# Pre-norm transformer block: rotary sliding-window attention and ternary-weight GELU feed-forward

A Trainium2 kernel in raw Bass, and a series of changes to it. Each change is traced through the code, then its result is given.

The kernel normalises `x`, transposes it through PSUM, and splits most fp32 matmul operands into a high and a low F32R part. For each head and chunk the tensor engine projects q or k, the vector and gpsimd engines apply the rotary tables, and a loop of `STEPS` steps computes windowed scores, softmax, transposed probabilities and the weighted v, while most projections of v and of the output are slipped in by `fills`. Output products are added into `xres`, normalised again, and run through a two-layer feed-forward whose weights are reduced to -1, 0 and 1. Eight PSUM banks (`PR`, `SC`, `PT`, `OT`, `VO`) are shared by several users in turn. Each engine runs its own program in order, and only counted semaphores order one engine against another.

## The inputs

The reference program's inputs, by name, type and shape:

~~~text
L0_attn_hidden_states: float32 [1, 1024, 256]
L0_attn_wq: float32 [256, 2048]
L0_attn_wk: float32 [256, 2048]
L0_attn_wv: float32 [256, 2048]
L0_attn_wo: float32 [2048, 256]
L0_ffn_w1: float32 [1024, 256]
L0_ffn_b1: float32 [1024]
L0_ffn_w2: float32 [256, 1024]
L0_ffn_b2: float32 [256]
~~~

## The kernel

This version passes the check below.

~~~python
from contextlib import ExitStack
import concourse.bass as bass
from concourse import mybir
P = 128
ALU = mybir.AluOpType
ACT = mybir.ActivationFunctionType
AX = mybir.AxisListType
F32 = mybir.dt.float32
F32R = mybir.dt.float32r
BIG = 3.4028234663852886e38
def preln_block_kernel(nc, x, wq, wk, wv, wo, w1t, b1, w2t, b2, cos_t, sin_t, in_prev, mask_t, ident, out):
    T, D = x.shape
    HD = P
    HEADS = wq.shape[1] // HD
    PAIRS = HEADS // 2
    NT = T // P
    KD = D // P
    F = w1t.shape[1]
    NF = F // P
    HALF = T // 2
    SCALE = float(HD) ** -0.5
    EPS_LN = 1e-5
    EPS_Q = 1e-8
    NW = D * F
    CHUNKS = 4 * HEADS
    STEPS = 4 * HEADS
    assert T == 1024 and D == 256 and F == 1024
    with ExitStack() as ctx:
        def sb(name, shape, dt=F32):
            return ctx.enter_context(nc.sbuf_tensor(name, shape, dt))
        def bank(name):
            return ctx.enter_context(nc.psum_tensor(name, [P, 512], F32))
        def sem(name):
            return ctx.enter_context(nc.semaphore(name))
        xres = sb("xres", [P, NT, D])
        xnorm = sb("xnorm", [P, NT, D])
        xT_hi = sb("xT_hi", [P, KD, T], F32R)
        xT_lo = sb("xT_lo", [P, KD, T], F32R)
        qk_raw = [sb(f"qk_raw{a}", [P, 2, KD, HD]) for a in range(2)]
        qk_hi = [sb(f"qk_hi{a}", [P, 2, KD, HD], F32R) for a in range(2)]
        qk_lo = [sb(f"qk_lo{a}", [P, 2, KD, HD], F32R) for a in range(2)]
        v_raw = sb("v_raw", [P, KD, 2 * HD])
        v_hi = sb("v_hi", [P, KD, 2 * HD], F32R)
        v_lo = sb("v_lo", [P, KD, 2 * HD], F32R)
        o_raw = sb("o_raw", [P, 2, D])
        o_hi = [sb(f"o_hi{i}", [P, 2, D], F32R) for i in range(2)]
        o_lo = [sb(f"o_lo{i}", [P, 2, D], F32R) for i in range(2)]
        turn = [sb(f"turn{i}", [P, 512]) for i in range(4)]
        by_sin = [sb(f"by_sin{i}", [P, 512]) for i in range(2)]
        swapped = [sb(f"swapped{i}", [P, 512]) for i in range(2)]
        cos_sb = sb("cos_sb", [P, T])
        sin_sb = sb("sin_sb", [P, T])
        in_prev_sb = sb("in_prev_sb", [P, P], mybir.dt.int32)
        mask_sb = sb("mask_sb", [P, 2, P])
        nothing = sb("nothing", [P, P])
        no_prev = sb("no_prev", [P, P])
        ident_sb = sb("ident_sb", [P, P])
        probs = [sb(f"probs{i}", [P, 2, P]) for i in range(2)]
        negmax = sb("negmax", [P, 2, 2])
        rowsum = sb("rowsum", [P, 2, 2])
        rinv = sb("rinv", [P, 2, 2])
        probsT = sb("probsT", [P, 2, 2, P])
        v_sb = sb("v_sb", [P, NT, 2 * HD])
        gT_hi = sb("gT_hi", [P, NF, T], F32R)
        gT_lo = sb("gT_lo", [P, NF, T], F32R)
        def rot_hi(head, w):
            return gT_hi[:, 2 * (head % 2) + w]
        def rot_lo(head, w):
            return gT_lo[:, 2 * (head % 2) + w]
        def oT_hi(head):
            return gT_hi[:, 4 + head % 4]
        def oT_lo(head):
            return gT_lo[:, 4 + head % 4]
        w1_raw = sb("w1_raw", [P, KD * F])
        w2_raw = sb("w2_raw", [P, NF * D])
        w1_sb = sb("w1_sb", [P, KD, F], F32R)
        w2_sb = sb("w2_sb", [P, NF, D], F32R)
        b1_sb = sb("b1_sb", [P, NF])
        b2_sb = sb("b2_sb", [P, D])
        stats = sb("stats", [P, NT, 6])
        mv = sb("mv", [P, NT, 2])
        rstd = sb("rstd", [P, NT])
        var_eps = sb("var_eps", [P, NT])
        minus_half = sb("minus_half", [P, NT])
        mean_ones = sb("mean_ones", [P, P])
        abs_sum = sb("abs_sum", [P, 2, 4])
        mean_abs = sb("mean_abs", [P, 2])
        thr = sb("thr", [P, 2, 2])
        final = xnorm
        PR = [bank(f"PR{i}") for i in range(2)]
        SC = [bank(f"SC{i}") for i in range(2)]
        PT = bank("PT")
        OT = bank("OT")
        VO = [bank(f"VO{i}") for i in range(2)]
        x_in = [sem(f"x_in{i}") for i in range(4)]
        sin_in = [sem(f"sin_in{i}") for i in range(2)]
        cos_in = [sem(f"cos_in{i}") for i in range(2)]
        mask_in = sem("mask_in")
        ident_in = sem("ident_in")
        bias_in = sem("bias_in")
        w12_in = sem("w12_in")
        qk_in = [sem(f"qk_in{a}") for a in range(2)]
        v_in = sem("v_in")
        o_in = sem("o_in")
        swap_in = [sem(f"swap_in{i}") for i in range(2)]
        consts_set = sem("consts_set")
        nothing_set = sem("nothing_set")
        no_prev_set = sem("no_prev_set")
        bn_done = sem("bn_done")
        aggr_done = sem("aggr_done")
        var_ready = sem("var_ready")
        rstd_ready = sem("rstd_ready")
        xn_ready = sem("xn_ready")
        xt_ready = sem("xt_ready")
        xt_hi_done = sem("xt_hi_done")
        xt_lo_done = sem("xt_lo_done")
        qkhi_done = sem("qkhi_done")
        qklo_done = sem("qklo_done")
        vhi_done = sem("vhi_done")
        vlo_done = sem("vlo_done")
        ohi_done = sem("ohi_done")
        olo_done = sem("olo_done")
        proj_done = sem("proj_done")
        cos_done = sem("cos_done")
        sin_done = sem("sin_done")
        rot_done = sem("rot_done")
        rothi_done = sem("rothi_done")
        rotlo_done = sem("rotlo_done")
        scores_done = sem("scores_done")
        merged = sem("merged")
        negmax_done = sem("negmax_done")
        exp_done = sem("exp_done")
        rinv_done = sem("rinv_done")
        scaled = sem("scaled")
        pt_done = sem("pt_done")
        pt_masked = sem("pt_masked")
        pv_done = sem("pv_done")
        othi_done = sem("othi_done")
        otlo_done = sem("otlo_done")
        v_done = sem("v_done")
        v_copied = sem("v_copied")
        wo_done = sem("wo_done")
        wo_added = sem("wo_added")
        abs_done = sem("abs_done")
        mean_done = sem("mean_done")
        mean_read = sem("mean_read")
        thr_done = sem("thr_done")
        below_done = sem("below_done")
        tern_done = sem("tern_done")
        h_done = sem("h_done")
        gelu_done = sem("gelu_done")
        ghi_done = [sem("ghi_dve"), sem("ghi_act")]
        glo_done = sem("glo_done")
        b2_added = sem("b2_added")
        y_done = sem("y_done")
        fin_done = sem("fin_done")
        out_done = sem("out_done")
        LP = STEPS - 8
        def step(n):
            if n < LP:
                return n // 4, n % 4
            s = n - LP
            return 2 * PAIRS - 2 + s // 2 % 2, 2 * (s // 4) + s % 2
        def chunk(m):
            if m < LP:
                return m // 4, m % 4
            s = m - LP
            return 2 * PAIRS - 2 + s // 2 % 2, 2 * (s // 4) + s % 2
        step_of = {step(n): n for n in range(STEPS)}
        chunk_of = {chunk(m): m for m in range(CHUNKS)}
        def fills(n):
            if n >= LP:
                e = 4 * PAIRS
                return ((("v", e - 3),), (("v", e - 2),), (("v", e - 1),), (("o", e - 8),), (("o", e - 7),),
                        (("o", e - 4), ("o", e - 3)), (("o", e - 6),), (("o", e - 5),))[n - LP]
            if n < 2:
                return (("v", n + 2),)
            p, s = n // 8, n % 8
            if s == 7:
                return (("v", 4 * p + 4),)
            if s < 3:
                return (("v", 4 * p + s + 1),) if p > 0 else ()
            return (("o", 4 * p + s - 7),) if p > 0 else ()
        in_banks = [("v", 0), ("v", 1)] + [f for n in range(STEPS) for f in fills(n)]
        in_banks += [("o", 4 * PAIRS - 2), ("o", 4 * PAIRS - 1)]
        o_at = {i: at for at, i in enumerate(i for kind, i in in_banks if kind == "o")}
        def before_in_bank(kind, i):
            at = in_banks.index((kind, i))
            earlier = [f for f in in_banks[:at] if f[1] % 2 == i % 2]
            return earlier[-1] if earlier else None
        def ot_bank(n):
            return VO[n % 2] if 2 <= n <= 5 else OT
        def half_of(c):
            return slice((c // 2) * HALF, (c // 2 + 1) * HALF)
        MEANS_AT = 20
        BELOW_AT = 25
        PIECES = 8
        def piece(k, i):
            w = (w1_raw, w2_raw)[k][:] if i is None else (w1_raw, w2_raw)[k][:, i * 512:(i + 1) * 512]
            d = (w1_sb, w2_sb)[k][:].rearrange("p a b -> p (a b)")[:, i * 512:(i + 1) * 512]
            return w, d
        hb = [PR[0], PR[1], SC[0], SC[1]]
        yb = [VO[0], VO[1], SC[0], SC[1], VO[0], VO[1], PT, OT]
        xt_banks = {(0, 0): SC, (0, 1): SC, (1, 0): PR, (1, 1): [PT, OT]}
        block = ctx.enter_context(nc.Block())
        @block.sync
        def _(sp):
            xv = x.rearrange("(t p) d -> p t d", p=P)
            ov = out.rearrange("(t p) d -> p t d", p=P)
            def load_head(head):
                a = head % 2
                for w, src in ((0, wq), (1, wk)):
                    s = src.rearrange("(k p) n -> p k n", p=P)
                    sp.dma_start(qk_raw[a][:, w], s[:, :, head * HD:(head + 1) * HD]).then_inc(qk_in[a], 16)
            def load_v(pair):
                s = wv.rearrange("(k p) n -> p k n", p=P)
                sp.dma_start(v_raw[:], s[:, :, pair * 2 * HD:(pair + 1) * 2 * HD]).then_inc(v_in, 16)
            def load_o(pair):
                s = wo[pair * 2 * HD:(pair + 1) * 2 * HD, :].rearrange("(a p) n -> p a n", p=P)
                sp.dma_start(o_raw[:], s).then_inc(o_in, 16)
            def load_table(half, table):
                hs = slice(half * HALF, (half + 1) * HALF)
                if table is cos_sb:
                    sp.dma_start(cos_sb[:, hs], cos_t[:, hs]).then_inc(cos_in[half], 16)
                else:
                    for to, fr in ((0, HD // 2), (HD // 2, 0)):
                        sp.dma_start(sin_sb[to:to + HD // 2, hs], sin_t[fr:fr + HD // 2, hs]).then_inc(sin_in[half], 16)
            def load_w12(i):
                if i < 4:
                    fs = slice(i * F // 4, (i + 1) * F // 4)
                    sp.dma_start(w1_raw[:].rearrange("p (k f) -> p k f", k=KD)[:, :, fs],
                                 w1t.rearrange("(k p) f -> p k f", p=P)[:, :, fs]).then_inc(w12_in, 16)
                else:
                    fs = slice((i - 4) * NF // 4, (i - 3) * NF // 4)
                    sp.dma_start(w2_raw[:].rearrange("p (f n) -> p f n", f=NF)[:, fs],
                                 w2t.rearrange("(f p) n -> p f n", p=P)[:, fs]).then_inc(w12_in, 16)
            def swap(m):
                sp.wait_ge(sin_done, m + 1)
                for to, fr in ((0, HD // 2), (HD // 2, 0)):
                    sp.dma_start(swapped[m % 2][to:to + HD // 2, :],
                                 by_sin[m % 2][fr:fr + HD // 2, :]).then_inc(swap_in[m % 2], 16)
            for i in range(2):
                sp.dma_start(xres[:, 2 * i:2 * i + 2], xv[:, 2 * i:2 * i + 2]).then_inc(x_in[i], 16)
            load_head(0)
            sp.dma_start(ident_sb[:], ident).then_inc(ident_in, 16)
            for i in range(2, 4):
                sp.dma_start(xres[:, 2 * i:2 * i + 2], xv[:, 2 * i:2 * i + 2]).then_inc(x_in[i], 16)
            load_table(0, sin_sb)
            load_v(0)
            load_table(0, cos_sb)
            load_table(1, sin_sb)
            load_head(1)
            load_table(1, cos_sb)
            sp.dma_start(in_prev_sb[:], in_prev).then_inc(mask_in, 16)
            sp.dma_start(mask_sb[:].rearrange("p b q -> p (b q)"), mask_t).then_inc(mask_in, 16)
            swap(0)
            swap(1)
            sp.wait_ge(qklo_done, 1)
            load_head(2)
            swap(2)
            swap(3)
            sp.wait_ge(vlo_done, 1)
            load_v(1)
            sp.wait_ge(qklo_done, 2)
            load_head(3)
            load_o(0)
            for n in range(STEPS - 4):
                p, s = n // 8, n % 8
                swap(n + 4)
                if 1 <= n <= 8:
                    load_w12(n - 1)
                if n == 10:
                    sp.dma_start(b1_sb[:], b1).then_inc(bias_in, 16)
                    sp.dma_start(b2_sb[:], b2.rearrange("(a d) -> a d", a=1).broadcast_to([P, D])).then_inc(bias_in, 16)
                if s == 3 and p < PAIRS - 2:
                    sp.wait_ge(qklo_done, 2 * p + 3)
                    load_head(2 * p + 4)
                if s == 7 and p < PAIRS - 2:
                    sp.wait_ge(qklo_done, 2 * p + 4)
                    load_head(2 * p + 5)
                if s == 5 and p < PAIRS - 2:
                    sp.wait_ge(vlo_done, p + 2)
                    load_v(p + 2)
                if s == 1 and p > 0:
                    sp.wait_ge(olo_done, p)
                    load_o(p)
            pieces = [(0, 2), (2, 4), (4, 6), (6, 7), (7, 8)]
            for t0, t1 in pieces:
                sp.wait_ge(fin_done, t1)
                sp.dma_start(ov[:, t0:t1], final[:, t0:t1]).then_inc(out_done, 16)
            sp.wait_ge(out_done, 16 * len(pieces))
        @block.tensor
        def _(pe):
            mm = nc.tensor.matmul
            def transpose_x(ln, half):
                banks = xt_banks[ln, half]
                if ln == 0 and half == 1:
                    pe.wait_ge(xt_lo_done, 2)
                if ln == 1 and half == 0:
                    pe.wait_ge(cos_done, CHUNKS)
                if ln == 1 and half == 1:
                    pe.wait_ge(pt_masked, STEPS)
                    pe.wait_ge(otlo_done, STEPS)
                for t in range(4):
                    pe.wait_ge(xn_ready, ln * NT + half * 4 + t + 1)
                    for kd in range(KD):
                        tr = nc.tensor.transpose(banks[kd][:, t * P:(t + 1) * P],
                                                 xnorm[:, half * 4 + t, kd * P:(kd + 1) * P], ident_sb[:])
                        if t == 3:
                            tr.then_inc(xt_ready, 1)
            def keep_warm(bank, products):
                for _ in range(products):
                    mm(bank[:, 0:P], mean_ones[:], mean_ones[:], start=True, stop=True)
            def bank_free(kind, i):
                user = before_in_bank(kind, i)
                if user is not None:
                    pe.wait_ge(*((v_copied, user[1] + 1) if user[0] == "v" else (wo_added, o_at[user[1]] + 1)))
            def project(m, split=None):
                head, c = chunk(m)
                a = head % 2
                if c == 0:
                    pe.wait_ge(qklo_done, head + 1)
                if m >= 2:
                    pe.wait_ge(cos_done, m - 1)
                n = 0
                for kd in range(KD):
                    if split is not None:
                        pe.wait_ge(xt_lo_done, split + kd + 1)
                    for wt, xt in ((qk_lo[a], xT_hi), (qk_hi[a], xT_lo), (qk_hi[a], xT_hi)):
                        last = mm(PR[m % 2][:], wt[:, c % 2, kd], xt[:, kd, half_of(c)],
                                  start=(n == 0), stop=(n == 3 * KD - 1))
                        n += 1
                last.then_inc(proj_done, 1)
            def project_v(v):
                p, c = v // 4, v % 4
                if c == 0:
                    pe.wait_ge(vlo_done, p + 1)
                if v in (4, 5):
                    pe.wait_ge(otlo_done, v + 1)
                bank_free("v", v)
                for i in range(2):
                    t = 2 * c + i
                    n = 0
                    for kd in range(KD):
                        for xt, wt in ((xT_hi, v_lo), (xT_lo, v_hi), (xT_hi, v_hi)):
                            last = mm(VO[v % 2][:, i * 256:(i + 1) * 256], xt[:, kd, t * P:(t + 1) * P], wt[:, kd],
                                      start=(n == 0), stop=(n == 3 * KD - 1))
                            n += 1
                last.then_inc(v_done, 1)
            def project_out(w):
                p, c = w // 4, w % 4
                if c == 0:
                    pe.wait_ge(olo_done, p + 1)
                pe.wait_ge(otlo_done, max(step_of[2 * p, c], step_of[2 * p + 1, c]) + 1)
                bank_free("o", w)
                for i in range(2):
                    t = 2 * c + i
                    n = 0
                    for a in range(2):
                        head = 2 * p + a
                        for ot, wt in ((oT_hi(head), o_lo[p % 2]), (oT_lo(head), o_hi[p % 2]), (oT_hi(head), o_hi[p % 2])):
                            last = mm(VO[w % 2][:, i * 256:(i + 1) * 256], ot[:, t * P:(t + 1) * P], wt[:, a],
                                      start=(n == 0), stop=(n == 5))
                            n += 1
                last.then_inc(wo_done, 1)
            def scores(n):
                head, j = step(n)
                if j % 2 == 0:
                    pe.wait_ge(rotlo_done, chunk_of[head, j + 1] + 1)
                if n >= 2:
                    pe.wait_ge(exp_done, 2 * n - 2)
                for i in range(2):
                    t = 2 * j + i
                    k0 = max(t - 1, 0)
                    o0 = i * 256 + (k0 - t + 1) * P
                    terms = ((rot_lo(head, 0), rot_hi(head, 1)), (rot_hi(head, 0), rot_lo(head, 1)),
                             (rot_hi(head, 0), rot_hi(head, 1)))
                    for p_, (q, k) in enumerate(terms):
                        last = mm(SC[n % 2][:, o0:(i + 1) * 256], q[:, t * P:(t + 1) * P], k[:, k0 * P:(t + 1) * P],
                                  start=(p_ == 0), stop=(p_ == 2))
                last.then_inc(scores_done, 1)
            def transpose_probs(n):
                pe.wait_ge(scaled, n + 1)
                if n > 0:
                    pe.wait_ge(pt_masked, n)
                if n == MEANS_AT:
                    pe.wait_ge(mean_read, 2)
                for i in range(2):
                    last = nc.tensor.transpose(PT[:, i * P:(i + 1) * P], probs[n % 2][:, i], ident_sb[:])
                last.then_inc(pt_done, 1)
            def weigh_v(n):
                head, j = step(n)
                a = head % 2
                pe.wait_ge(pt_masked, n + 1)
                pe.wait_ge(v_copied, 4 * (head // 2) + j + 1)
                if n in (2, 3):
                    bank_free("v", n + 2)
                elif n > 0:
                    pe.wait_ge(otlo_done, {4: 3, 5: 4, 6: 2}.get(n, n))
                for i in range(2):
                    t = 2 * j + i
                    b0 = 1 if t == 0 else 0
                    for b in range(b0, 2):
                        last = mm(ot_bank(n)[:, i * P:(i + 1) * P], v_sb[:, t - 1 + b, a * HD:(a + 1) * HD],
                                  probsT[:, i, b], start=(b == b0), stop=(b == 1))
                last.then_inc(pv_done, 1)
            def means_of_abs():
                pe.wait_ge(abs_done, 8)
                pe.wait_ge(pt_masked, MEANS_AT - 1)
                mm(PT[:, 256:264], mean_ones[:], abs_sum[:].rearrange("p k i -> p (k i)"),
                   start=True, stop=True).then_inc(mean_done, 1)
            def fill(n):
                for kind, i in fills(n):
                    (project_v if kind == "v" else project_out)(i)
            def ffn1(k):
                half, f = k // NF, k % NF
                if k == 0:
                    pe.wait_ge(tern_done, 4)
                if k in (2, 3):
                    pe.wait_ge(exp_done, 2 * STEPS)
                if k >= 4:
                    pe.wait_ge(glo_done, k - 3)
                if k in (10, 11):
                    pe.wait_ge(fin_done, k - 7)
                for kd in range(KD):
                    if f == 0:
                        pe.wait_ge(xt_lo_done, (2 + half) * KD + kd + 1)
                    for p_, xt in enumerate((xT_lo, xT_hi)):
                        last = mm(hb[k % 4][:], w1_sb[:, kd, f * P:(f + 1) * P],
                                  xt[:, kd, half * HALF:(half + 1) * HALF],
                                  start=(kd == 0 and p_ == 0), stop=(kd == KD - 1 and p_ == 1))
                last.then_inc(h_done, 1)
            def ffn2(g):
                tiles = (2 * g, 2 * g + 1)
                if g == 0:
                    pe.wait_ge(tern_done, 8)
                    pe.wait_ge(wo_added, 4 * PAIRS)
                if g == 2:
                    pe.wait_ge(fin_done, 2)
                if g == 3:
                    pe.wait_ge(xt_lo_done, 4 * KD)
                for f in range(NF):
                    if g % 2 == 0 or f == NF - 1:
                        pe.wait_ge(glo_done, (g // 2) * NF + f + 1)
                    for t in tiles:
                        for p_, gt in enumerate((gT_lo, gT_hi)):
                            last = mm(yb[t][:, 0:256], gt[:, f, t * P:(t + 1) * P], w2_sb[:, f],
                                      start=(f == 0 and p_ == 0), stop=(f == NF - 1 and p_ == 1))
                        if f == NF - 1:
                            last.then_inc(y_done, 1)
            pe.wait_ge(consts_set, 1)
            keep_warm(VO[0], 13)
            pe.wait_ge(ident_in, 16)
            transpose_x(0, 0)
            keep_warm(VO[0], 7)
            project(0, 0)
            project(1)
            project_v(0)
            project_v(1)
            transpose_x(0, 1)
            project(2, KD)
            for n in range(STEPS):
                scores(n)
                if n == 0:
                    project(3)
                    fill(0)
                if n == MEANS_AT:
                    means_of_abs()
                if n > 0:
                    transpose_probs(n - 1)
                if n + 4 < CHUNKS:
                    project(n + 4)
                if n == STEPS - 1:
                    transpose_x(1, 0)
                if n > 0:
                    fill(n)
                    weigh_v(n - 1)
            ffn1(0)
            ffn1(1)
            transpose_probs(STEPS - 1)
            ffn1(2)
            weigh_v(STEPS - 1)
            ffn1(3)
            project_out(4 * PAIRS - 2)
            ffn1(4)
            project_out(4 * PAIRS - 1)
            for k in range(5, NF):
                ffn1(k)
            ffn2(0)
            transpose_x(1, 1)
            ffn2(1)
            for k in range(NF, 2 * NF):
                ffn1(k)
            ffn2(2)
            ffn2(3)
        @block.scalar
        def _(act):
            copy = nc.scalar.copy
            def xt_hi(ln, half):
                banks = xt_banks[ln, half]
                for kd in range(KD):
                    act.wait_ge(xt_ready, ln * 4 + half * 2 + kd + 1)
                    copy(xT_hi[:, kd, half * HALF:(half + 1) * HALF], banks[kd][:]).then_inc(xt_hi_done, 1)
            def qkhi(head):
                a = head % 2
                act.wait_ge(qk_in[a], 32 * (head // 2 + 1))
                if head >= 2:
                    act.wait_ge(proj_done, 4 * (head - 1))
                copy(qk_hi[a][:], qk_raw[a][:]).then_inc(qkhi_done, 1)
            def vhi(pair):
                act.wait_ge(v_in, 16 * (pair + 1))
                if pair > 0:
                    act.wait_ge(v_done, 4 * pair)
                copy(v_hi[:], v_raw[:]).then_inc(vhi_done, 1)
            def ohi(pair):
                act.wait_ge(o_in, 16 * (pair + 1))
                if pair > 1:
                    act.wait_ge(wo_done, 4 * (pair - 1))
                copy(o_hi[pair % 2][:], o_raw[:]).then_inc(ohi_done, 1)
            def rothi(m):
                head, c = chunk(m)
                act.wait_ge(rot_done, m + 1)
                copy(rot_hi(head, c % 2)[:, half_of(c)], turn[m % 4][:]).then_inc(rothi_done, 1)
            def exps(n):
                act.wait_ge(negmax_done, n + 1)
                for i in range(2):
                    nc.scalar.activation(probs[n % 2][:, i], SC[n % 2][:, i * 256 + P:(i + 1) * 256], ACT.Exp,
                                         bias=negmax[:, n % 2, i:i + 1],
                                         accum_out=rowsum[:, n % 2, i:i + 1]).then_inc(exp_done, 1)
            def scale_probs(n):
                act.wait_ge(rinv_done, n + 1)
                for i in range(2):
                    last = nc.scalar.activation(probs[n % 2][:, i], probs[n % 2][:, i], ACT.Copy,
                                                scale=rinv[:, n % 2, i:i + 1])
                last.then_inc(scaled, 1)
            def copy_v(v):
                c = v % 4
                act.wait_ge(v_done, v + 1)
                copy(v_sb[:, 2 * c:2 * c + 2], VO[v % 2][:].rearrange("p (t n) -> p t n", t=2)).then_inc(v_copied, 1)
            def ot_hi(n):
                head, j = step(n)
                act.wait_ge(pv_done, n + 1)
                copy(oT_hi(head)[:, 2 * j * P:(2 * j + 2) * P], ot_bank(n)[:, 0:256]).then_inc(othi_done, 1)
            def abs_sums(i):
                act.wait_ge(w12_in, 16 * 8)
                raw, dest = piece(i // 4, i % 4)
                nc.scalar.activation(dest, raw, ACT.Abs,
                                     accum_out=abs_sum[:, i // 4, i % 4:i % 4 + 1]).then_inc(abs_done, 1)
            def gelu(k):
                act.wait_ge(h_done, k + 1)
                nc.scalar.activation(hb[k % 4][:], hb[k % 4][:], ACT.Gelu,
                                     bias=b1_sb[:, k % NF:k % NF + 1]).then_inc(gelu_done, 1)
            def ghi(k):
                hs = slice((k // NF) * HALF, (k // NF + 1) * HALF)
                act.wait_ge(gelu_done, k + 1)
                copy(gT_hi[:, k % NF, hs], hb[k % 4][:]).then_inc(ghi_done[1], 1)
            nc.scalar.preload_act_table(ACT.Exp)
            qkhi(0)
            xt_hi(0, 0)
            vhi(0)
            qkhi(1)
            copy_v(0)
            xt_hi(0, 1)
            rothi(0)
            rothi(1)
            copy_v(1)
            for n in range(STEPS):
                p, s = n // 8, n % 8
                if n >= 2:
                    ot_hi(n - 2)
                if n == STEPS - 1:
                    xt_hi(1, 0)
                exps(n)
                if n == STEPS - 1:
                    ot_hi(n - 1)
                    nc.scalar.preload_act_table(ACT.Gelu)
                if n > 0:
                    for kind, i in fills(n - 1):
                        if kind == "v":
                            copy_v(i)
                scale_probs(n)
                if n == 0:
                    rothi(2)
                if n + 3 < CHUNKS:
                    rothi(n + 3)
                if s == 1 and p < PAIRS - 1:
                    qkhi(2 * p + 2)
                if s == 3 and p < PAIRS - 1:
                    vhi(p + 1)
                if s == (4 if p == PAIRS - 2 else 5) and p < PAIRS - 1:
                    qkhi(2 * p + 3)
                if s == 7 and p < PAIRS - 1:
                    ohi(p)
                if s == 2 and p == PAIRS - 1:
                    ohi(p)
                if 10 <= n < 18:
                    abs_sums(n - 10)
            act.wait_ge(bias_in, 32)
            for k in range(2 * NF):
                gelu(k)
                if k == 1:
                    ot_hi(STEPS - 1)
                if k % 2 == 1:
                    ghi(k)
                if k == NF - 1:
                    xt_hi(1, 1)
        @block.vector
        def _(dve):
            tt = nc.vector.tensor_tensor
            def tile_stats(ln, t):
                if ln == 0:
                    dve.wait_ge(x_in[t // 2], 16)
                else:
                    dve.wait_ge(wo_added, max(o_at[4 * PAIRS - 8 + t // 2], o_at[4 * PAIRS - 4 + t // 2]) + 1)
                nc.vector.bn_stats(stats[:, t], xres[:, t]).then_inc(bn_done, 1)
            def moments(ln, half):
                hs = slice(half * 4, half * 4 + 4)
                for t in range(half * 4, half * 4 + 4):
                    dve.wait_ge(bn_done, ln * NT + t + 1)
                    nc.vector.bn_aggr(mv[:, t], stats[:, t]).then_inc(aggr_done, 1)
                dve.wait_ge(aggr_done, ln * NT + half * 4 + 4)
                nc.vector.tensor_scalar(var_eps[:, hs], mv[:, hs, 1], EPS_LN, None, ALU.add).then_inc(var_ready, 1)
            def normalise(ln, half):
                dve.wait_ge(rstd_ready, 2 * ln + half + 1)
                for t in range(half * 4, half * 4 + 4):
                    nc.vector.tensor_scalar(xnorm[:, t], xres[:, t], mv[:, t, 0:1], rstd[:, t:t + 1],
                                            ALU.subtract, ALU.mult).then_inc(xn_ready, 1)
            def xt_lo(ln, half):
                banks = xt_banks[ln, half]
                hs = slice(half * HALF, (half + 1) * HALF)
                for kd in range(KD):
                    dve.wait_ge(xt_hi_done, ln * 4 + half * 2 + kd + 1)
                    tt(xT_lo[:, kd, hs], banks[kd][:], xT_hi[:, kd, hs].bitcast(F32),
                       ALU.subtract).then_inc(xt_lo_done, 1)
            def times_table(dest, m, table):
                c = chunk(m)[1]
                if c % 2 == 0:
                    return nc.vector.scalar_tensor_tensor(dest[:], PR[m % 2][:], SCALE, table[:, half_of(c)],
                                                          ALU.mult, ALU.mult)
                return tt(dest[:], PR[m % 2][:], table[:, half_of(c)], ALU.mult)
            def times_sin(m):
                dve.wait_ge(proj_done, m + 1)
                if m >= 2:
                    dve.wait_ge(rot_done, m - 1)
                times_table(by_sin[m % 2], m, sin_sb).then_inc(sin_done, 1)
            def times_cos(m):
                if m >= 4:
                    dve.wait_ge(rotlo_done, m - 3)
                times_table(turn[m % 4], m, cos_sb).then_inc(cos_done, 1)
            def rotate(m):
                dve.wait_ge(swap_in[m % 2], 32 * (m // 2 + 1))
                dve.wait_ge(cos_done, m + 1)
                tt(turn[m % 4][:], turn[m % 4][:], swapped[m % 2][:], ALU.add).then_inc(rot_done, 1)
            def rotlo(m):
                head, c = chunk(m)
                dve.wait_ge(rothi_done, m + 1)
                tt(rot_lo(head, c % 2)[:, half_of(c)], turn[m % 4][:], rot_hi(head, c % 2)[:, half_of(c)].bitcast(F32),
                   ALU.subtract).then_inc(rotlo_done, 1)
            def merge(n):
                j = step(n)[1]
                dve.wait_ge(scores_done, n + 1)
                sc = SC[n % 2][:].rearrange("p (i b k) -> p i b k", i=2, b=2)
                if j == 0:
                    tt(sc[:, 0, 1], sc[:, 0, 1], no_prev[:], ALU.add)
                    nc.vector.copy_predicated(sc[:, 1, 1], in_prev_sb[:], sc[:, 1, 0]).then_inc(merged, 1)
                else:
                    nc.vector.copy_predicated(sc[:, :, 1], in_prev_sb[:].unsqueeze(1).broadcast_to([P, 2, P]),
                                              sc[:, :, 0]).then_inc(merged, 1)
                dve.wait_ge(merged, n + 1)
                nc.vector.tensor_reduce(negmax[:, n % 2], sc[:, :, 1], AX.X, ALU.max,
                                        negate=True).then_inc(negmax_done, 1)
            def inverse_sum(n):
                dve.wait_ge(exp_done, 2 * n + 2)
                nc.vector.reciprocal(rinv[:, n % 2], rowsum[:, n % 2]).then_inc(rinv_done, 1)
            def mask_pt(n):
                dve.wait_ge(pt_done, n + 1)
                if n > 0:
                    dve.wait_ge(pv_done, n)
                tt(probsT[:], PT[:, 0:256].rearrange("p (i q) -> p i q", i=2).unsqueeze(2).broadcast_to([P, 2, 2, P]),
                   mask_sb[:].unsqueeze(1).broadcast_to([P, 2, 2, P]), ALU.mult).then_inc(pt_masked, 1)
            def ot_lo(n):
                head, j = step(n)
                dve.wait_ge(othi_done, n + 1)
                ts = slice(2 * j * P, (2 * j + 2) * P)
                tt(oT_lo(head)[:, ts], ot_bank(n)[:, 0:256], oT_hi(head)[:, ts].bitcast(F32), ALU.subtract).then_inc(otlo_done, 1)
            def add_out(w):
                c = w % 4
                dve.wait_ge(wo_done, o_at[w] + 1)
                ts = slice(2 * c, 2 * c + 2)
                tt(xres[:, ts], VO[w % 2][:].rearrange("p (t d) -> p t d", t=2), xres[:, ts], ALU.add).then_inc(wo_added, 1)
            def mean_sums():
                dve.wait_ge(mean_done, 1)
                for k in range(2):
                    nc.vector.tensor_reduce(mean_abs[:, k:k + 1], PT[:, 256 + 4 * k:260 + 4 * k], AX.X,
                                            ALU.add).then_inc(mean_read, 1)
            def thresholds():
                dve.wait_ge(mean_read, 2)
                nc.vector.tensor_scalar(thr[:, :, 0], mean_abs[:], EPS_Q, 0.5, ALU.max, ALU.mult)
                nc.vector.tensor_scalar(thr[:, :, 1], mean_abs[:], EPS_Q, -0.5, ALU.max, ALU.mult).then_inc(thr_done, 1)
            def ternary(i):
                raw, dest = piece(i // 4, i % 4)
                dve.wait_ge(below_done, i + 1)
                if i == 0:
                    dve.wait_ge(thr_done, 1)
                nc.vector.scalar_tensor_tensor(dest, raw, thr[:, i // 4, 0:1], dest.bitcast(F32), ALU.is_gt,
                                               ALU.subtract).then_inc(tern_done, 1)
            def ghi(k):
                hs = slice((k // NF) * HALF, (k // NF + 1) * HALF)
                dve.wait_ge(gelu_done, k + 1)
                nc.vector.tensor_copy(gT_hi[:, k % NF, hs], hb[k % 4][:]).then_inc(ghi_done[0], 1)
            def glo(k):
                hs = slice((k // NF) * HALF, (k // NF + 1) * HALF)
                dve.wait_ge(ghi_done[k % 2], k // 2 + 1)
                tt(gT_lo[:, k % NF, hs], hb[k % 4][:], gT_hi[:, k % NF, hs].bitcast(F32),
                   ALU.subtract).then_inc(glo_done, 1)
            def finish(t):
                dve.wait_ge(b2_added, t + 1)
                dve.wait_ge(y_done, t + 1)
                tt(final[:, t], yb[t][:, 0:256], xres[:, t], ALU.add).then_inc(fin_done, 1)
            nc.vector.memset(mean_ones[:], 1.0 / NW)
            nc.vector.memset(minus_half[:], -0.5).then_inc(consts_set, 1)
            for t in range(4):
                tile_stats(0, t)
            moments(0, 0)
            normalise(0, 0)
            tile_stats(0, 4)
            tile_stats(0, 5)
            xt_lo(0, 0)
            tile_stats(0, 6)
            tile_stats(0, 7)
            moments(0, 1)
            dve.wait_ge(sin_in[0], 32)
            times_sin(0)
            dve.wait_ge(cos_in[0], 16)
            times_cos(0)
            times_sin(1)
            times_cos(1)
            normalise(0, 1)
            rotate(0)
            rotate(1)
            xt_lo(0, 1)
            rotlo(0)
            rotlo(1)
            dve.wait_ge(nothing_set, 1)
            dve.wait_ge(mask_in, 32)
            nc.vector.copy_predicated(no_prev[:], in_prev_sb[:], nothing[:]).then_inc(no_prev_set, 1)
            dve.wait_ge(sin_in[1], 32)
            times_sin(2)
            dve.wait_ge(cos_in[1], 16)
            times_cos(2)
            dve.wait_ge(no_prev_set, 1)
            for n in range(STEPS):
                if n == STEPS - 2:
                    add_out(4 * PAIRS - 3)
                    tile_stats(1, 2)
                    tile_stats(1, 3)
                    moments(1, 0)
                if n == STEPS - 1:
                    ot_lo(n - 2)
                merge(n)
                if n > 0:
                    mask_pt(n - 1)
                if n == MEANS_AT:
                    mean_sums()
                if 1 < n < STEPS - 1:
                    ot_lo(n - 2)
                if n == 0:
                    times_sin(3)
                    times_cos(3)
                if n == STEPS - 2:
                    normalise(1, 0)
                if n + 4 < CHUNKS:
                    times_sin(n + 4)
                inverse_sum(n)
                if n + 4 < CHUNKS:
                    times_cos(n + 4)
                if n <= LP + 4:
                    for kind, w in fills(n - 1):
                        if kind == "o" and n > 0:
                            add_out(w)
                if n == LP + 4:
                    add_out(4 * PAIRS - 7)
                if n == STEPS - 3:
                    add_out(4 * PAIRS - 4)
                    tile_stats(1, 0)
                    tile_stats(1, 1)
                if n == STEPS - 2:
                    add_out(4 * PAIRS - 6)
                if n == MEANS_AT:
                    thresholds()
                i = (n - BELOW_AT - 1) // 2
                if n > BELOW_AT and (n - BELOW_AT) % 2 == 1 and i < PIECES:
                    ternary(i)
            xt_lo(1, 0)
            add_out(4 * PAIRS - 5)
            ot_lo(STEPS - 2)
            mask_pt(STEPS - 1)
            ghi(0)
            glo(0)
            ot_lo(STEPS - 1)
            glo(1)
            add_out(4 * PAIRS - 2)
            ghi(2)
            glo(2)
            glo(3)
            tile_stats(1, 4)
            tile_stats(1, 5)
            add_out(4 * PAIRS - 1)
            tile_stats(1, 6)
            tile_stats(1, 7)
            moments(1, 1)
            ghi(4)
            glo(4)
            normalise(1, 1)
            glo(5)
            ghi(6)
            glo(6)
            glo(7)
            xt_lo(1, 1)
            for t in range(4):
                finish(t)
            for k in range(NF, 2 * NF, 2):
                ghi(k)
                glo(k)
                glo(k + 1)
            for t in range(4, NT):
                finish(t)
        @block.gpsimd
        def _(pool):
            tt = nc.gpsimd.tensor_tensor
            def rsqrt(ln, half):
                hs = slice(half * 4, half * 4 + 4)
                pool.wait_ge(var_ready, 2 * ln + half + 1)
                tt(rstd[:, hs], var_eps[:, hs], minus_half[:, hs], ALU.pow).then_inc(rstd_ready, 1)
            def qklo(head):
                a = head % 2
                pool.wait_ge(qkhi_done, head + 1)
                tt(qk_lo[a][:], qk_raw[a][:], qk_hi[a][:].bitcast(F32), ALU.subtract).then_inc(qklo_done, 1)
            def vlo(pair):
                pool.wait_ge(vhi_done, pair + 1)
                tt(v_lo[:], v_raw[:], v_hi[:].bitcast(F32), ALU.subtract).then_inc(vlo_done, 1)
            def olo(pair):
                pool.wait_ge(ohi_done, pair + 1)
                tt(o_lo[pair % 2][:], o_raw[:], o_hi[pair % 2][:].bitcast(F32), ALU.subtract).then_inc(olo_done, 1)
            def rotate(m):
                pool.wait_ge(swap_in[m % 2], 32 * (m // 2 + 1))
                pool.wait_ge(cos_done, m + 1)
                tt(turn[m % 4][:], turn[m % 4][:], swapped[m % 2][:], ALU.add).then_inc(rot_done, 1)
            def rotlo(m):
                head, c = chunk(m)
                pool.wait_ge(rothi_done, m + 1)
                tt(rot_lo(head, c % 2)[:, half_of(c)], turn[m % 4][:], rot_hi(head, c % 2)[:, half_of(c)].bitcast(F32),
                   ALU.subtract).then_inc(rotlo_done, 1)
            def below(i):
                raw, dest = piece(i // 4, i % 4)
                if i == 0:
                    pool.wait_ge(thr_done, 1)
                nc.gpsimd.tensor_scalar(dest, raw, thr[:, i // 4, 1:2], None, ALU.is_lt).then_inc(below_done, 1)
            nc.gpsimd.memset(nothing[:], -BIG)
            nc.gpsimd.memset(no_prev[:], 0.0).then_inc(nothing_set, 1)
            pool.wait_ge(consts_set, 1)
            rsqrt(0, 0)
            pool.wait_ge(xn_ready, 4)
            qklo(0)
            vlo(0)
            rsqrt(0, 1)
            pool.wait_ge(rot_done, 2)
            qklo(1)
            rotate(2)
            pool.wait_ge(rotlo_done, 2)
            for n in range(STEPS - 2):
                p, s = n // 8, n % 8
                rotlo(n + 2)
                if n + 3 < CHUNKS:
                    rotate(n + 3)
                if s == 2 and p < PAIRS - 1:
                    qklo(2 * p + 2)
                if s == 4 and p < PAIRS - 1:
                    vlo(p + 1)
                if s == (5 if p == PAIRS - 2 else 6) and p < PAIRS - 1:
                    qklo(2 * p + 3)
                if s == 0 and p > 0:
                    olo(p - 1)
                if s == 3 and p == PAIRS - 1:
                    olo(p)
                if n >= BELOW_AT and (n - BELOW_AT) % 2 == 0 and (n - BELOW_AT) // 2 < PIECES:
                    below((n - BELOW_AT) // 2)
            rsqrt(1, 0)
            pool.wait_ge(bias_in, 32)
            for half in range(2):
                if half == 1:
                    rsqrt(1, 1)
                pool.wait_ge(xn_ready, NT + 4 * half + 4)
                for t in range(4 * half, 4 * half + 4):
                    tt(xres[:, t], xres[:, t], b2_sb[:], ALU.add).then_inc(b2_added, 1)
def tables(T, HD):
    import numpy as np
    inv_freq = (np.float32(1.0) / np.power(np.float32(10000.0), np.arange(0, HD, 2, dtype=np.float32) / np.float32(HD))).astype(np.float32)
    freqs = np.arange(T, dtype=np.float32)[:, None] * inv_freq[None, :]
    c, s = np.cos(freqs).astype(np.float32).T, np.sin(freqs).astype(np.float32).T
    q = np.arange(HD)[:, None]
    k = np.arange(HD)[None, :]
    prev = k > q
    mask_t = np.concatenate([prev.T, ~prev.T], 1)
    return {"cos_t": np.concatenate([c, c], 0), "sin_t": np.concatenate([-s, s], 0),
            "in_prev": prev.astype(np.int32), "mask_t": mask_t.astype(np.float32), "ident": np.eye(HD, dtype=np.float32)}
def kernel(L0_attn_hidden_states, L0_attn_wq, L0_attn_wk, L0_attn_wv, L0_attn_wo, L0_ffn_w1, L0_ffn_b1, L0_ffn_w2,
           L0_ffn_b2):
    import numpy as np
    import concourse.bacc as bacc
    from concourse.bass_utils import run_bass_kernel_spmd as run
    x = np.asarray(L0_attn_hidden_states)
    arrays = {"x": x[0], "wq": L0_attn_wq, "wk": L0_attn_wk, "wv": L0_attn_wv, "wo": L0_attn_wo,
              "w1t": np.asarray(L0_ffn_w1).T, "b1": np.asarray(L0_ffn_b1).reshape(-1, P).T, "w2t": np.asarray(L0_ffn_w2).T, "b2": L0_ffn_b2,
              **tables(x.shape[1], P)}
    arrays = {k: np.ascontiguousarray(v) for k, v in arrays.items()}
    nc = bacc.Bacc("TRN2", target_bir_lowering=False, num_devices=1)
    args = {k: nc.dram_tensor(f"in_{k}", v.shape, mybir.dt.from_np(v.dtype), kind="ExternalInput").ap()
            for k, v in arrays.items()}
    out = nc.dram_tensor("out_y", x[0].shape, F32, kind="ExternalOutput").ap()
    preln_block_kernel(nc, out=out, **args)
    r = run(nc, [{f"in_{k}": v for k, v in arrays.items()}], core_ids=[0])
    return r.results[0]["out_y"].reshape(x.shape)
~~~

## The check

Each version is built for the chip and then run in the instruction-level simulator with its race detector on. The run must end, and the outputs must be finite and agree with the reference within bounds. A version can fail by a data race (a PSUM bank conflict among them), a semaphore race, a deadlock, NaN or inf, wrong values, a read of memory that it has not written, or a refusal by the build. The simulator fills memory that was never written with NaN and refuses most reads of bytes that still belong to an earlier tile.

## Change 1, to the kernel above

~~~diff
--- before.py
+++ after.py
@@ -558,20 +558,20 @@
             qkhi(0)
             xt_hi(0, 0)
             vhi(0)
-            qkhi(1)
             copy_v(0)
             xt_hi(0, 1)
+            copy_v(1)
             rothi(0)
+            qkhi(1)
             rothi(1)
-            copy_v(1)
+            rothi(2)
             for n in range(STEPS):
                 p, s = n // 8, n % 8
                 if n >= 2:
                     ot_hi(n - 2)
+                exps(n)
                 if n == STEPS - 1:
                     xt_hi(1, 0)
-                exps(n)
-                if n == STEPS - 1:
                     ot_hi(n - 1)
                     nc.scalar.preload_act_table(ACT.Gelu)
                 if n > 0:
@@ -579,8 +579,6 @@
                         if kind == "v":
                             copy_v(i)
                 scale_probs(n)
-                if n == 0:
-                    rothi(2)
                 if n + 3 < CHUNKS:
                     rothi(n + 3)
                 if s == 1 and p < PAIRS - 1:
~~~

On the scalar engine the change moves `copy_v(1)` ahead of `rothi(0)`, `qkhi(1)` behind it, `rothi(2)` ahead of the step loop, and the last step's `exps` ahead of `xt_hi(1, 0)`. Two things are to be checked: whether everything `rothi(2)` waits for can finish before `exps(0)` runs, and whether `exps(STEPS - 1)` depends on nothing that waits for `xt_hi(1, 0)`.

`rothi(2)` waits for `rot_done` at 3. `rotate(0)` and `rotate(1)` stand on the vector engine ahead of its step loop, and `rotate(2)` on the gpsimd engine behind `qklo(1)`, which needs `qkhi(1)`. That copy now lies between `rothi(0)` and `rothi(1)`, still ahead of `rothi(2)`. `rotate(2)` further needs `swap(2)` and `cos_done` at 3. `project(2, KD)`, `times_sin(2)` and `times_cos(2)` all precede the step loops of their engines, and the `rotlo(0)` and `rotlo(1)` ahead of them need only `rothi(0)` and `rothi(1)`. No `exps` is in the chain, so `rothi(2)` completes first. `copy_v(1)` needs `project_v(1)`, which the tensor engine issues before `transpose_x(0, 1)`, so its earlier place stalls nothing.

`exps(STEPS - 1)` waits for `negmax_done` at `STEPS`, from `merge(STEPS - 1)`, which needs `scores(STEPS - 1)`. `xt_hi_done` above 4 is waited for only by `xt_lo(1, 0)` and `xt_lo(1, 1)`, which the vector engine issues after its loop. The tensor engine's first wait on that result is in `ffn1(0)`, also after the loop. Nothing closes a circle.

Verdict: it passes the check.

Result: the version passed the check.

## Change 2, on top of change 1

~~~diff
--- before.py
+++ after.py
@@ -253,12 +253,10 @@
             load_table(1, cos_sb)
             sp.dma_start(in_prev_sb[:], in_prev).then_inc(mask_in, 16)
             sp.dma_start(mask_sb[:].rearrange("p b q -> p (b q)"), mask_t).then_inc(mask_in, 16)
-            swap(0)
-            swap(1)
+            for m in range(4):
+                swap(m)
             sp.wait_ge(qklo_done, 1)
             load_head(2)
-            swap(2)
-            swap(3)
             sp.wait_ge(vlo_done, 1)
             load_v(1)
             sp.wait_ge(qklo_done, 2)
@@ -455,26 +453,30 @@
             keep_warm(VO[0], 7)
             project(0, 0)
             project(1)
+            transpose_x(0, 1)
             project_v(0)
             project_v(1)
-            transpose_x(0, 1)
             project(2, KD)
-            for n in range(STEPS):
+            project(3)
+            scores(0)
+            scores(1)
+            fill(0)
+            project(4)
+            transpose_probs(0)
+            fill(1)
+            weigh_v(0)
+            project(5)
+            for n in range(2, STEPS):
                 scores(n)
-                if n == 0:
-                    project(3)
-                    fill(0)
                 if n == MEANS_AT:
                     means_of_abs()
-                if n > 0:
-                    transpose_probs(n - 1)
+                transpose_probs(n - 1)
                 if n + 4 < CHUNKS:
                     project(n + 4)
                 if n == STEPS - 1:
                     transpose_x(1, 0)
-                if n > 0:
-                    fill(n)
-                    weigh_v(n - 1)
+                fill(n)
+                weigh_v(n - 1)
             ffn1(0)
             ffn1(1)
             transpose_probs(STEPS - 1)
@@ -558,26 +560,33 @@
             qkhi(0)
             xt_hi(0, 0)
             vhi(0)
+            xt_hi(0, 1)
+            qkhi(1)
             copy_v(0)
-            xt_hi(0, 1)
+            rothi(0)
+            rothi(1)
             copy_v(1)
-            rothi(0)
-            qkhi(1)
-            rothi(1)
+            exps(0)
+            scale_probs(0)
             rothi(2)
-            for n in range(STEPS):
+            exps(1)
+            rothi(3)
+            copy_v(2)
+            scale_probs(1)
+            rothi(4)
+            qkhi(2)
+            for n in range(2, STEPS):
                 p, s = n // 8, n % 8
-                if n >= 2:
-                    ot_hi(n - 2)
+                ot_hi(n - 2)
+                if n == STEPS - 1:
+                    xt_hi(1, 0)
                 exps(n)
                 if n == STEPS - 1:
-                    xt_hi(1, 0)
                     ot_hi(n - 1)
                     nc.scalar.preload_act_table(ACT.Gelu)
-                if n > 0:
-                    for kind, i in fills(n - 1):
-                        if kind == "v":
-                            copy_v(i)
+                for kind, i in fills(n - 1):
+                    if kind == "v":
+                        copy_v(i)
                 scale_probs(n)
                 if n + 3 < CHUNKS:
                     rothi(n + 3)
@@ -731,23 +740,43 @@
             times_sin(0)
             dve.wait_ge(cos_in[0], 16)
             times_cos(0)
+            normalise(0, 1)
             times_sin(1)
             times_cos(1)
-            normalise(0, 1)
+            xt_lo(0, 1)
             rotate(0)
             rotate(1)
-            xt_lo(0, 1)
-            rotlo(0)
-            rotlo(1)
             dve.wait_ge(nothing_set, 1)
             dve.wait_ge(mask_in, 32)
             nc.vector.copy_predicated(no_prev[:], in_prev_sb[:], nothing[:]).then_inc(no_prev_set, 1)
+            rotlo(0)
+            rotlo(1)
             dve.wait_ge(sin_in[1], 32)
             times_sin(2)
+            times_sin(3)
+            dve.wait_ge(no_prev_set, 1)
+            merge(0)
             dve.wait_ge(cos_in[1], 16)
             times_cos(2)
-            dve.wait_ge(no_prev_set, 1)
-            for n in range(STEPS):
+            merge(1)
+            inverse_sum(0)
+            times_cos(3)
+            dve.wait_ge(rot_done, 3)
+            rotate(3)
+            mask_pt(0)
+            times_sin(4)
+            inverse_sum(1)
+            times_cos(4)
+            rotlo(3)
+            times_sin(5)
+            merge(2)
+            mask_pt(1)
+            ot_lo(0)
+            times_cos(5)
+            inverse_sum(2)
+            times_sin(6)
+            times_cos(6)
+            for n in range(3, STEPS):
                 if n == STEPS - 2:
                     add_out(4 * PAIRS - 3)
                     tile_stats(1, 2)
@@ -756,15 +785,11 @@
                 if n == STEPS - 1:
                     ot_lo(n - 2)
                 merge(n)
-                if n > 0:
-                    mask_pt(n - 1)
+                mask_pt(n - 1)
                 if n == MEANS_AT:
                     mean_sums()
-                if 1 < n < STEPS - 1:
+                if n < STEPS - 1:
                     ot_lo(n - 2)
-                if n == 0:
-                    times_sin(3)
-                    times_cos(3)
                 if n == STEPS - 2:
                     normalise(1, 0)
                 if n + 4 < CHUNKS:
@@ -774,7 +799,7 @@
                     times_cos(n + 4)
                 if n <= LP + 4:
                     for kind, w in fills(n - 1):
-                        if kind == "o" and n > 0:
+                        if kind == "o":
                             add_out(w)
                 if n == LP + 4:
                     add_out(4 * PAIRS - 7)
@@ -860,13 +885,14 @@
             rsqrt(0, 0)
             pool.wait_ge(xn_ready, 4)
             qklo(0)
+            rsqrt(0, 1)
             vlo(0)
-            rsqrt(0, 1)
-            pool.wait_ge(rot_done, 2)
             qklo(1)
             rotate(2)
-            pool.wait_ge(rotlo_done, 2)
-            for n in range(STEPS - 2):
+            rotlo(2)
+            rotate(4)
+            pool.wait_ge(rotlo_done, 4)
+            for n in range(2, STEPS - 2):
                 p, s = n // 8, n % 8
                 rotlo(n + 2)
                 if n + 3 < CHUNKS:
~~~

The change writes out the first steps by hand on the tensor, scalar, vector and gpsimd engines in a new order, and moves `rotate(3)` and `rotlo(3)` to the vector engine. Two things are to be checked: whether the new opening orders leave no cycle of waits among the engines, and whether each count of `rot_done` and `rotlo_done` implies that the chunks its waiters need are finished.

`scores(0)` needs `rotlo(0)` and `rotlo(1)`, and those need `rothi(0)` and `rothi(1)`, behind `copy_v(0)`, whose `project_v(0)` precedes `scores(0)`. `merge(0)` frees `exps(0)` and `times_cos(2)`; with `swap(2)` that lets `rotate(2)` meet `dve.wait_ge(rot_done, 3)`. `mask_pt(0)` needs `scale_probs(0)`, served by `inverse_sum(0)`, and `project(4)`, served by `times_cos(2)`. `rotlo(3)` needs `rothi(3)`, behind `exps(1)`, which `merge(1)` served. `merge(2)` needs `scores(2)`, and `ot_lo(0)` needs `rothi(4)`, whose `rotate(4)` follows `times_cos(4)`. Every need stands earlier, so there is no cycle.

`rotate(2)` needs `cos_done` at 3, and `times_cos(2)` follows `rotate(1)`. `rotate(3)` waits for 3, and `rotate(4)` needs `times_cos(4)`, behind `rotate(3)`. Each `rot_done` count therefore names its chunks.

For `rotlo_done`, chunks 0 and 1 come first, then 2 and 3 in either order. `pool.wait_ge(rotlo_done, 4)` holds `rotlo(4)` back, so 4 means chunks 0 to 3. `times_cos(6)`, which waits for 3, stands behind `merge(2)` and so behind that 4.

Verdict: it passes the check.

Result: the version passed the check.

## Change 3, on top of change 2

~~~diff
--- before.py
+++ after.py
@@ -891,7 +891,6 @@
             rotate(2)
             rotlo(2)
             rotate(4)
-            pool.wait_ge(rotlo_done, 4)
             for n in range(2, STEPS - 2):
                 p, s = n // 8, n % 8
                 rotlo(n + 2)
~~~

The change removes the gpsimd engine's wait for `rotlo_done` at 4 between `rotate(4)` and its step loop. Two things are to be checked: whether `rotlo_done` can reach the 4 that `scores(2)` waits for only after the vector engine's `rotlo(3)` has written its part of `rot_lo`, and whether `times_cos(6)` overwrites `turn[2]` only after the gpsimd engine's `rotlo(2)` has read it.

`scores(2)` waits for `rotlo_done` at `chunk_of[0, 3] + 1`, which is 4, and reads keys of tiles 3 to 5 from `rot_lo(0, 1)`. The second half of that row is written by the vector engine's `rotlo(3)`. The count gets two from the vector engine's `rotlo(0)` and `rotlo(1)`, one from the gpsimd engine's `rotlo(2)`, and one each from `rotlo(3)` on the vector engine and `rotlo(4)` on gpsimd.

`rotlo(4)` waits only for `rothi_done` at 5. `rothi(4)` needs `rotate(4)`, which needs `times_cos(4)`, and the vector engine issues that just before `rotlo(3)`. Nothing in this chain needs `rotlo(3)` finished. So chunks 0, 1, 2 and 4 can make the 4, and `scores(2)` may pass on either engine's increment, with `rot_lo` of chunk 3 unwritten.

`times_cos(6)` waits for 3, but stands behind `merge(2)` and thus behind `scores(2)`. Without `rotlo(2)`, gpsimd's in-order queue withholds `rotlo(4)` too, leaving at most 3, so `turn[2]` is safe. The count of 4 remains ambiguous.

Verdict: it fails with a semaphore race.

Result: the version failed with a semaphore race.

~~~text
SemaphoreRace: Pool (I-5412) increments semaphore 140:rotlo_done from 4 to 5 and is not ordered after PE (I-522)'s wait for it >= 4, which can be met by DVE (I-4174) (incremented it to 4) and also by this update: on hardware the wait may pass after either.
~~~

## Change 4, on top of change 2

~~~diff
--- before.py
+++ after.py
@@ -333,8 +333,6 @@
                 p, c = v // 4, v % 4
                 if c == 0:
                     pe.wait_ge(vlo_done, p + 1)
-                if v in (4, 5):
-                    pe.wait_ge(otlo_done, v + 1)
                 bank_free("v", v)
                 for i in range(2):
                     t = 2 * c + i
@@ -391,10 +389,8 @@
                 a = head % 2
                 pe.wait_ge(pt_masked, n + 1)
                 pe.wait_ge(v_copied, 4 * (head // 2) + j + 1)
-                if n in (2, 3):
-                    bank_free("v", n + 2)
-                elif n > 0:
-                    pe.wait_ge(otlo_done, {4: 3, 5: 4, 6: 2}.get(n, n))
+                if n > 0:
+                    pe.wait_ge(otlo_done, n)
                 for i in range(2):
                     t = 2 * j + i
                     b0 = 1 if t == 0 else 0
~~~

With the opening steps written out by hand, the change drops the `otlo_done` waits in `project_v` and has `weigh_v(n)` wait for `otlo_done` at `n` whenever `n` exceeds 0. Two things are to be checked: whether `ot_lo(n - 1)` can always finish without needing `weigh_v(n)`, and whether `project_v(4)` and `project_v(5)` write `VO` only after `ot_lo(4)` and `ot_lo(5)` have read it.

The old rule already gave `n` for `n` of 1 and for 7 and above, so only `weigh_v(2)` to `weigh_v(6)` wait differently. `ot_lo(n - 1)` stands in vector step `n + 1`, behind `merge(n + 1)` and `mask_pt(n)`. These need `scores(n + 1)`, `transpose_probs(n)` and `pv_done` at `n`, and `ot_hi(n - 1)` needs the same `pv_done`. The tensor engine issues `scores(n + 1)`, `transpose_probs(n)` and `weigh_v(n - 1)` before `weigh_v(n)`. The handwritten part ends with `times_sin(6)` and `times_cos(6)`, which need `project(6)` of tensor step 2, also ahead of `weigh_v(2)`. So `ot_lo(n - 1)` never needs `weigh_v(n)`.

`project_v(4)` lies in `fill(7)`, behind `weigh_v(5)` of step 6 and its `otlo_done` at 5, which `ot_lo(4)` raises after reading `VO[0]`. `project_v(5)` lies in `fill(8)`, behind `weigh_v(6)` and its 6, raised by `ot_lo(5)` after reading `VO[1]`. Both writes follow the reads. `weigh_v(2)` and `weigh_v(3)` still wait for `v_copied` at 3 and 4, the counts of `copy_v(2)` and `copy_v(3)` on their banks.

Verdict: it passes the check.

Result: the version passed the check.

## Change 5, to the kernel above

This one passes the check and is taken as given; later changes start from it.

~~~diff
--- before.py
+++ after.py
@@ -192,6 +192,8 @@
             return VO[n % 2] if 2 <= n <= 5 else OT
         def half_of(c):
             return slice((c // 2) * HALF, (c // 2 + 1) * HALF)
+        def turned_first(n):
+            return 8 <= n < STEPS - 3
         MEANS_AT = 20
         BELOW_AT = 25
         PIECES = 8
@@ -460,13 +462,15 @@
             transpose_x(0, 1)
             project(2, KD)
             for n in range(STEPS):
+                if n == MEANS_AT:
+                    means_of_abs()
+                if turned_first(n):
+                    transpose_probs(n - 1)
                 scores(n)
                 if n == 0:
                     project(3)
                     fill(0)
-                if n == MEANS_AT:
-                    means_of_abs()
-                if n > 0:
+                if n > 0 and not turned_first(n):
                     transpose_probs(n - 1)
                 if n + 4 < CHUNKS:
                     project(n + 4)
@@ -757,11 +761,13 @@
                     moments(1, 0)
                 if n == STEPS - 1:
                     ot_lo(n - 2)
-                merge(n)
-                if n > 0:
+                if turned_first(n):
                     mask_pt(n - 1)
                 if n == MEANS_AT:
                     mean_sums()
+                merge(n)
+                if n > 0 and not turned_first(n):
+                    mask_pt(n - 1)
                 if 1 < n < STEPS - 1:
                     ot_lo(n - 2)
                 if n == 0:
~~~

## Change 6, on top of change 5

~~~diff
--- before.py
+++ after.py
@@ -337,8 +337,6 @@
                 p, c = v // 4, v % 4
                 if c == 0:
                     pe.wait_ge(vlo_done, p + 1)
-                if v in (4, 5):
-                    pe.wait_ge(otlo_done, v + 1)
                 bank_free("v", v)
                 for i in range(2):
                     t = 2 * c + i
@@ -395,10 +393,8 @@
                 a = head % 2
                 pe.wait_ge(pt_masked, n + 1)
                 pe.wait_ge(v_copied, 4 * (head // 2) + j + 1)
-                if n in (2, 3):
-                    bank_free("v", n + 2)
-                elif n > 0:
-                    pe.wait_ge(otlo_done, {4: 3, 5: 4, 6: 2}.get(n, n))
+                if n > 0:
+                    pe.wait_ge(otlo_done, n)
                 for i in range(2):
                     t = 2 * j + i
                     b0 = 1 if t == 0 else 0
~~~

In the version with `turned_first`, the change removes two `otlo_done` waits from `project_v` and gives `weigh_v` one rule, `otlo_done` at `n`. Two things are to be checked: whether `weigh_v(2)` and `weigh_v(3)` still follow the `copy_v` reads of their `VO` banks, and whether the waits before `project_v(4)` and `project_v(5)` on the tensor engine cover `ot_lo(4)` and `ot_lo(5)`.

`ot_bank` gives `VO[0]` to `weigh_v(2)` and `VO[1]` to `weigh_v(3)`. `step(2)` is head 0, `j` 2, so the wait `4 * (head // 2) + j + 1` on `v_copied` is 3; for `weigh_v(3)` it is 4. The scalar engine raises `v_copied` in the order of `copy_v`, so these counts mean that `copy_v(2)` and `copy_v(3)` have read their banks. Both weighings follow. `weigh_v(4)` and `weigh_v(5)` wait for `otlo_done` at 4 and 5, past the `ot_lo(2)` and `ot_lo(3)` that used the same banks.

`fill(7)` is `project_v(4)`, and `weigh_v(5)` of step 6 before it waits for `otlo_done` at 5, the count of `ot_lo(4)`. `fill(8)` is `project_v(5)`, and `weigh_v(6)` of step 7 waits for 6, the count of `ot_lo(5)`. Step 8 is the first turned one; on the tensor engine it only moves `transpose_probs(7)` ahead of `scores(8)`, and both still precede `fill(8)`. The cover holds. In steps 3 to 7 `scores(n)` and `transpose_probs(n - 1)` precede `weigh_v(n - 1)`, so `ot_lo(n - 2)` can finish.

Verdict: it passes the check.

Result: the version passed the check.
